# A change to a kernel

A Trainium2 kernel in Tile for eight cores. Each change is traced through the code before it is run; then its result is given, and at the end why.

## The reference

~~~python
import numpy as np
import jax
import jax.numpy as jnp
def _softmax(x, axis=-1):
    return jax.nn.softmax(x, axis=axis)
def _gelu(x):
    return jax.nn.gelu(x, approximate=True)
def _silu(x):
    return jax.nn.silu(x)
def _sigmoid(x):
    return jax.nn.sigmoid(x)
def _layernorm(x, axis=-1, eps=1e-05):
    m = jnp.mean(x, axis=axis, keepdims=True)
    v = jnp.var(x, axis=axis, keepdims=True)
    return (x - m) / jnp.sqrt(v + eps)
def _scatter_add(tgt, idx, src, axis=0):
    return tgt.at[idx].add(src)
def _segment_sum(src, seg, n):
    return jax.ops.segment_sum(src, seg, n)
kernel_name = 'mk_macaron_d1_jaxref_r8_3c8860'
def setup_float32(seed: int=0):
    np.random.seed(seed)
    _w = jnp.asarray
    def _L0_attn_setup():
        import jax, jax.numpy as jnp
        import numpy as np
        D_MODEL = 128
        NUM_HEADS = 16
        D_K = D_MODEL // NUM_HEADS
        B, S = (4, 256)
        key = jax.random.key(0)
        k1, k2, k3 = jax.random.split(key, 3)
        x = jax.random.normal(k1, (B, S, D_MODEL), dtype=jnp.float32)
        w_qkv = jax.random.normal(k2, (3, NUM_HEADS, D_K, D_MODEL), dtype=jnp.float32) / np.sqrt(D_MODEL)
        w_o = jax.random.normal(k3, (D_MODEL, D_MODEL), dtype=jnp.float32) / np.sqrt(D_MODEL)
        return {'x': x, 'w_qkv': w_qkv, 'w_o': w_o}
    _L0_attn_in = _L0_attn_setup()
    def _L0_ffn_setup():
        import jax, jax.numpy as jnp
        import numpy as np
        B, S, D, F, E = (4, 256, 128, 512, 8)
        key = jax.random.key(0)
        ks = jax.random.split(key, 7)
        s1 = 1.0 / np.sqrt(D)
        s2 = 1.0 / np.sqrt(F)
        x = jax.random.normal(ks[0], (B, S, D), dtype=jnp.float32)
        W1 = jax.random.uniform(ks[1], (E, D, F), jnp.float32, -s1, s1)
        b1 = jax.random.uniform(ks[2], (E, F), jnp.float32, -s1, s1)
        W2 = jax.random.uniform(ks[3], (E, F, D), jnp.float32, -s2, s2)
        b2 = jax.random.uniform(ks[4], (E, D), jnp.float32, -s2, s2)
        Wr = jax.random.uniform(ks[5], (D, E), jnp.float32, -s1, s1)
        br = jax.random.uniform(ks[6], (E,), jnp.float32, -s1, s1)
        return {'x': x, 'W1': W1, 'b1': b1, 'W2': W2, 'b2': b2, 'Wr': Wr, 'br': br}
    _L0_ffn_in = _L0_ffn_setup()
    _d = {'L0_attn_x': _L0_attn_in['x'], 'L0_attn_w_qkv': _L0_attn_in['w_qkv'], 'L0_attn_w_o': _L0_attn_in['w_o'], 'L0_ffn_W1': _L0_ffn_in['W1'], 'L0_ffn_b1': _L0_ffn_in['b1'], 'L0_ffn_W2': _L0_ffn_in['W2'], 'L0_ffn_b2': _L0_ffn_in['b2'], 'L0_ffn_Wr': _L0_ffn_in['Wr'], 'L0_ffn_br': _L0_ffn_in['br']}
    _x0 = _d['L0_attn_x']
    _d['L0_attn_x'] = jax.random.normal(jax.random.fold_in(jax.random.key(0), 1), (8, 512, 128), dtype=_x0.dtype)
    del _x0
    return _d
def reference_float32(L0_attn_x, L0_attn_w_qkv, L0_attn_w_o, L0_ffn_W1, L0_ffn_b1, L0_ffn_W2, L0_ffn_b2, L0_ffn_Wr, L0_ffn_br):
    def _L0_attn_ref(x, w_qkv, w_o):
        import jax, jax.numpy as jnp
        import numpy as np
        D_MODEL = 128
        NUM_HEADS = 16
        D_K = D_MODEL // NUM_HEADS
        B, S = (4, 256)
        seq_len = x.shape[-2]
        d_k = w_qkv.shape[-2]
        qkv = jnp.einsum('bsm,qhkm->qbhsk', x, w_qkv)
        Q, K, V = (qkv[0], qkv[1], qkv[2])
        scores = jnp.einsum('bhsk,bhtk->bhst', Q, K) / jnp.sqrt(jnp.asarray(d_k, x.dtype))
        causal = jnp.tril(jnp.ones((seq_len, seq_len), dtype=bool))
        scores = jnp.where(causal, scores, -jnp.inf)
        probs = jax.nn.softmax(scores, axis=-1)
        attn = jnp.einsum('bhst,bhtk->bhsk', probs, V)
        b, h, s, k = attn.shape
        attn_cat = jnp.transpose(attn, (0, 2, 1, 3)).reshape(b, s, h * k)
        return jnp.einsum('bsd,md->bsm', attn_cat, w_o)
    def _L0_ffn_ref(x, W1, b1, W2, b2, Wr, br):
        import jax, jax.numpy as jnp
        import numpy as np
        B, S, D, F, E = (4, 256, 128, 512, 8)
        b, s, d = x.shape
        e = Wr.shape[1]
        logits = x @ Wr + br
        idx = jnp.argmax(logits, axis=-1)
        probs = jax.nn.softmax(logits, axis=-1)
        gates = jnp.take_along_axis(probs, idx[..., None], axis=-1)[..., 0]
        xf = x.reshape(-1, d)
        idxf = idx.reshape(-1)
        gf = gates.reshape(-1)
        out = jnp.zeros_like(xf)
        for ei in range(e):
            h = jax.nn.gelu(xf @ W1[ei] + b1[ei], approximate=False)
            y = h @ W2[ei] + b2[ei]
            mask = (idxf == ei).astype(xf.dtype)
            out = out + y * (gf * mask)[:, None]
        return out.reshape(b, s, d)
    x = L0_attn_x
    x = x + 0.5 * _L0_ffn_ref(_layernorm(x, axis=-1), L0_ffn_W1, L0_ffn_b1, L0_ffn_W2, L0_ffn_b2, L0_ffn_Wr, L0_ffn_br)
    x = x + _L0_attn_ref(_layernorm(x, axis=-1), L0_attn_w_qkv, L0_attn_w_o)
    x = x + 0.5 * _L0_ffn_ref(_layernorm(x, axis=-1), L0_ffn_W1, L0_ffn_b1, L0_ffn_W2, L0_ffn_b2, L0_ffn_Wr, L0_ffn_br)
    return x
_drawn_inputs = setup_float32
def setup_float32(seed=0):
    import zlib
    import numpy as np
    out = dict(_drawn_inputs(seed))
    spreads = {}
    factors = {'L0_ffn_b1': 8.0, 'L0_ffn_b2': 8.0, 'L0_ffn_br': 4.507}
    for name, (base, spread) in spreads.items():
        noise = np.random.default_rng([zlib.crc32(name.encode()), seed]).standard_normal(out[name].shape)
        drawn = base * np.exp(spread * noise) if base else spread * noise
        out[name] = jnp.asarray(drawn.astype(out[name].dtype))
    for name, factor in factors.items():
        out[name] = (out[name] * factor).astype(out[name].dtype)
    return out
def setup_inputs():
    return {k: jnp.asarray(v).astype(jnp.bfloat16) for k, v in setup_float32(0).items()}
def reference(**inputs):
    out = reference_float32(**{k: v.astype(jnp.float32) for k, v in inputs.items()})
    return jax.tree.map(lambda v: v.astype(jnp.bfloat16), out)
~~~

## The kernel

This version passes the check below. Parts that the changes do not touch are left out, as marked.

~~~python
from collections import deque
from concourse import bass, mybir
from concourse.libnrt import PhysicalAddress, get_dma_mask_from_physical, logical_to_physical_core_id
from concourse.masks import make_identity
F32 = mybir.dt.float32
BF16 = mybir.dt.bfloat16
ACT = mybir.ActivationFunctionType
ALU = mybir.AluOpType
AX = mybir.AxisListType
CORES = 8
T, D, H, DK, E, F = 512, 128, 16, 8, 8, 512
NT = T // 128
EPS = 1e-5
EXP_SET = "natural_log_exp_and_others"
def input_shard_spec():
    return {"L0_attn_x": (("core_a", "core_b", "hbm"), None, None)}
def kernel(tc, ins, outs):
    nc = tc.nc
    out = outs[0]
    with (
        tc.sbuf_pool(name="const", bufs=1) as const,
        tc.sbuf_pool(name="work", bufs=2) as work,
# ... lines 23 to 26 left out
    ):
        every = [const.tile([128, CORES, 2, D], BF16, name=f"every{i}") for i in range(2)]
        w1_sb = [const.tile([D, 4, 128, 4], BF16, name=f"w1_sb{i}") for i in range(2)]
# ... lines 30 to 32 left out
        wr_sb = const.tile([D, E], BF16, name="wr_sb")
        wr_raw = const.tile([D, E], BF16, name="wr_raw")
# ... lines 35 to 37 left out
        ident = const.tile([128, 128], BF16, name="ident")
        make_identity(nc, ident[:])
        drop = const.tile([128, 128], BF16, name="drop")
        nc.gpsimd.affine_select(out=drop[:], in_=ident[:], compare_op=ALU.is_ge, fill=-1.0, base=126,
                                pattern=[[0, 128]], channel_multiplier=-1)
# ... lines 43 to 74 left out
def body(tc, ins, const, work, act, spare, ident, drop, w1_sb, wr_sb, wr_raw, send):
# ... lines 76 to 78 left out
    HT = 256
    x_bf = const.tile([128, 2, 2, D], BF16, name="x_bf")
    w1_last = const.tile([128, E - 4, F], BF16, name="w1_last")
    w1_raw = const.tile([D, E, F], BF16, name="w1_raw")
    w2_sb = const.tile([128, E, 4, D], BF16, name="w2_sb")
    def load_x(i):
        nc.sync.dma_start(out=x_bf[:, i, :, :],
                          in_=x[0, i * HT:(i + 1) * HT, :].rearrange("(p j) d -> p j d", j=2))
    def load_w1(es):
        nc.sync.dma_start(out=w1_raw[:, es, :], in_=W1[es, :, :].rearrange("e d f -> d e f"))
    def load_w2(es):
        nc.sync.dma_start(out=w2_sb[:, es, :, :], in_=W2[es, :, :].rearrange("e (p g) d -> p e g d", p=128))
    def load_last(es):
        n = es.stop - es.start
        nc.sync.dma_start(out=w1_last[:, es.start - 4:es.stop - 4, :],
                          in_=W1[es, D - 1, :].unsqueeze(0).broadcast_to([128, n, F]))
# ... lines 95 to 107 left out
    wqkv_rows = const.tile([128, 3, D], BF16, name="wqkv_rows")
    nc.sync.dma_start(out=wqkv_rows[:], in_=wqkv[:, :, :, :].rearrange("q h k m -> (h k) q m"))
    wo_rows = const.tile([D, D], BF16, name="wo_rows")
    nc.sync.dma_start(out=wo_rows[:], in_=wo[:, :])
    b2_sb = const.tile([128, D], BF16, name="b2_sb")
    nc.vector.memset(b2_sb[:], 0.0)
    nc.sync.dma_start(out=b2_sb[0:E, :], in_=b2[:, :])
    gate_pad = [const.tile([128, 2, 128], BF16, name=f"gate_pad{i}") for i in range(2)]
    gate_turn = [0]
    zeros = const.tile([128, 512], BF16, name="zeros")
    nc.vector.memset(zeros[:].bitcast(mybir.dt.uint32), 0)
    eps_t = const.tile([128, 1], F32, name="eps_t")
    nc.vector.memset(eps_t[:], EPS)
    xf = [const.tile([128, 2, D], BF16, name=f"xf{i}") for i in range(4)]
    for t in xf:
        nc.vector.memset(t[:, :, D - 1:D], 1.0)
    order = const.tile([128, 2, E], F32, name="order")
    for e in range(E):
        nc.vector.memset(order[:, :, e], float(E - e))
    mhalf = const.tile([128, 2], F32, name="mhalf")
# ... lines 128 to 130 left out
    ones = const.tile([128, 128], BF16, name="ones")
    hmask = const.tile([128, H, HT], BF16, name="hmask")
    v = const.tile([128, NT, H, DK + 1], BF16, name="v")
    nc.gpsimd.memset(ones[:], 1.0)
    nc.gpsimd.memset(v[:, :, :, DK:DK + 1], 1.0)
    def build_hmask(c):
        part = hmask[:, 4 * c:4 * c + 4, :]
        nc.gpsimd.affine_select(out=part, in_=ones[:, 0:4].unsqueeze(2).broadcast_to([128, 4, HT]),
                                compare_op=ALU.is_ge, fill=0.0, base=-4 * DK * c,
                                pattern=[[-DK, 4], [0, HT]], channel_multiplier=1)
        nc.gpsimd.affine_select(out=part, in_=part, compare_op=ALU.is_ge, fill=0.0, base=4 * DK * c + DK - 1,
                                pattern=[[DK, 4], [0, HT]], channel_multiplier=-1)
    wqkv_t = const.tile([D, 3, D], BF16, name="wqkv_t")
    wo_t = const.tile([D, D], BF16, name="wo_t")
    q_t = [const.tile([128, HT], BF16, name=f"q_t{i}") for i in range(2)]
    qm = [const.tile([128, H, HT], BF16, name=f"qm{i}") for i in range(2)]
    k_t = [const.tile([128, HT], BF16, name=f"k_t{i}") for i in range(2)]
    class Half:
        pass
    halves = [Half(), Half()]
    final = [const.tile([128, 2, D], BF16, name=f"final{i}") for i in range(2)]
    with (
        tc.psum_pool(name="big", bufs=2) as big,
        tc.psum_pool(name="pso", bufs=1) as pso,
        tc.psum_pool(name="psy", bufs=3) as psy,
    ):
        pool = [work, act]
        def new_py():
            if pool[0] is spare:
                return big.tile([128, 4, HT], F32, name="big")[:, 0:2, :].rearrange("p a (b c) -> p a b c", b=2)
            return psy.tile([128, 2, 2, D], F32, name="py")[:]
        def new_flat():
            return new_py().rearrange("p a b c -> p (a b c)")
        own = [True]
        def new_side():
            if pool[0] is spare or not own[0]:
                return new_py()
            return pso.tile([128, 2, 2, D], F32, name="po")[:]
        def ln_stats(st, src):
            stats = pool[0].tile([128, 2, 6], F32, name="stats")
            st.mv = pool[0].tile([128, 2, 2], F32, name="mv")
            for j in range(2):
                nc.vector.bn_stats(stats[:, j, :], src[j])
            for j in range(2):
                nc.vector.bn_aggr(st.mv[:, j, :], stats[:, j, :])
        def ln_rstd(st, by_exp):
            st.rstd = pool[0].tile([128, 2], F32, name="rstd")
            if by_exp:
                lnv = pool[0].tile([128, 2], F32, name="lnv")
                nc.scalar.activation(lnv[:], st.mv[:, :, 1], ACT.Ln, bias=eps_t[:])
                nc.scalar.activation(st.rstd[:], lnv[:], ACT.Exp, scale=-0.5)
            else:
                nc.vector.tensor_scalar(st.rstd[:], st.mv[:, :, 1], EPS, None, op0=ALU.add)
                nc.gpsimd.tensor_tensor(st.rstd[:], st.rstd[:], mhalf[:], op=ALU.pow)
        def ln_apply(st, src, dst):
            st.xn = dst
            w = D if dst is None else D - 1
            if dst is None:
                st.xn = pool[0].tile([128, 2, D], BF16, name="xn")
            for j in range(2):
                nc.vector.tensor_scalar(st.xn[:, j, 0:w], src[j][:, 0:w], st.mv[:, j, 0:1], st.rstd[:, j:j + 1],
                                        op0=ALU.subtract, op1=ALU.mult)
        def ln_transpose(st):
            st.pt = pt = new_side().rearrange("p a b c -> p (a b c)")[:, 0:128].bitcast(BF16)
            for j in range(2):
                nc.tensor.transpose(pt[:, j * 128:(j + 1) * 128], st.xn[:, j, :], ident[:])
        def ln_evacuate(st, natural=False, on_act=False):
            pt = st.pt
            st.xnt = pool[0].tile([D, HT], BF16, name="xnt", bufs=4)
            if natural:
                (nc.scalar.copy if on_act else nc.vector.tensor_copy)(st.xnt[:].rearrange("d (p j) -> d j p", j=2),
                                      pt.rearrange("d (j p) -> d j p", j=2))
            else:
                nc.vector.tensor_copy(st.xnt[:], pt)
        def route_logits(st):
            st.pl = pl = new_side().rearrange("p a b c -> p (a b c)")[:, 0:2 * E].rearrange("p (j e) -> p j e", j=2)
            for j in range(2):
                nc.tensor.matmul(pl[:, j, :], st.xnt[:, j * 128:(j + 1) * 128], wr_sb[:], start=True, stop=True)
        def route_max(st):
            st.mx = pool[0].tile([128, 2], F32, name="mx")
            st.lm = pool[0].tile([128, 2, E], F32, name="lm")
            return [
                lambda: nc.vector.tensor_reduce(st.mx[:], st.pl, axis=AX.X, op=ALU.max),
                lambda: nc.vector.tensor_tensor(st.lm[:], st.pl, st.mx[:].unsqueeze(2).broadcast_to([128, 2, E]),
                                                op=ALU.subtract),
            ]
        def route_exp(st, by_tanh):
            st.ex = pool[0].tile([128, 2, E], F32, name="ex")
            if by_tanh:
                nc.scalar.activation(st.ex[:], st.lm[:], ACT.Tanh, scale=0.5)
            else:
                nc.scalar.activation(st.ex[:], st.lm[:], ACT.Exp)
        def route_gate(st, by_tanh):
            st.tw = pool[0].tile([128, 2, E], F32, name="tw")
            st.tm = pool[0].tile([128, 2], F32, name="tm")
            den = pool[0].tile([128, 2, E], F32, name="den")
            sm = pool[0].tile([128, 2], F32, name="sm")
            gt = pool[0].tile([128, 2], F32, name="gt")
            st.gate = pool[0].tile([128, 2, E], F32, name="gate")
            st.gp = gate_pad[gate_turn[0] % 2]
            gate_turn[0] += 1
            top = [
                lambda: nc.vector.scalar_tensor_tensor(st.tw[:], st.lm[:], 0.0, order[:], op0=ALU.is_ge, op1=ALU.mult),
                lambda: nc.vector.tensor_reduce(st.tm[:], st.tw[:], axis=AX.X, op=ALU.max),
                lambda: nc.vector.tensor_tensor(st.tw[:], st.tw[:], st.tm[:].unsqueeze(2).broadcast_to([128, 2, E]),
                                                op=ALU.is_equal),
            ]
            exp = [
                lambda: nc.vector.tensor_scalar(den[:], st.ex[:], -1.0, 1.0, op0=ALU.mult, op1=ALU.add),
                lambda: nc.vector.reciprocal(den[:], den[:]),
                lambda: nc.vector.scalar_tensor_tensor(st.ex[:], st.ex[:], 1.0, den[:], op0=ALU.add, op1=ALU.mult),
            ] if by_tanh else []
            exp += [
                lambda: nc.vector.tensor_reduce(sm[:], st.ex[:], axis=AX.X, op=ALU.add),
                lambda: nc.vector.reciprocal(gt[:], sm[:]),
            ]
            last = [
                lambda: nc.vector.scalar_tensor_tensor(st.gate[:], st.tw[:], 0.5,
                                                       gt[:].unsqueeze(2).broadcast_to([128, 2, E]),
                                                       op0=ALU.mult, op1=ALU.mult),
                lambda: nc.vector.tensor_copy(st.gp[:, :, 0:E], st.gate[:]),
            ]
            both = []
            for n in range(max(len(top), len(exp))):
                both += top[n:n + 1] + exp[n:n + 1]
            return both + last
        small = deque()
        def run(ops):
            for op in ops:
                op()
        def fill(n):
            while small and n:
                small.popleft()()
                n -= 1
        def gate_transpose(st):
            gp = st.gp
            st.pg = pg = new_side().rearrange("p a b c -> p (a b c)")[:, 0:128].bitcast(BF16)
            for j in range(2):
                nc.tensor.transpose(pg[:, j * 128:(j + 1) * 128], gp[:, j, :], ident[:])
        def gate_evacuate(st, on_act=False):
            st.gatet = pool[0].tile([128, HT], BF16, name="gatet")
            (nc.scalar.copy if on_act else nc.vector.tensor_copy)(st.gatet[:], st.pg)
        def route_bias(st):
            st.py = py = new_py()[:, 0, :, :]
            for j in range(2):
                nc.tensor.matmul(py[:, j, :], st.gatet[:, j * 128:(j + 1) * 128], b2_sb[:], start=True, stop=True)
        def add_bias(st):
            for j in range(2):
                nc.vector.tensor_tensor(st.acc[j][:], st.py[:, j, :], st.acc[j][:], op=ALU.add)
        def ffn_item(st, e, src, out=None):
            box = {}
            def front():
                ph = big.tile([128, 4, HT], F32, name="big")
                for b in range(4):
                    nc.tensor.matmul(ph[:, b, :], w1_sb[e % 2][:, e // 2, :, b], st.xnt[:], start=True, stop=True)
                ht = pool[1].tile([128, 4, HT], BF16, name="ht")
                nc.scalar.activation(ht[:], ph[:], ACT.Gelu)
                box["ht"] = ht
            def back():
                ht = box["ht"]
                box["py"] = py = new_py()[:, 0, :, :]
                for j in range(2):
                    for b in range(4):
                        nc.tensor.matmul(py[:, j, :], ht[:, b, j * 128:(j + 1) * 128], w2_sb[:, e, b, :],
                                         start=(b == 0), stop=(b == 3))
            def gather():
                py = box["py"]
                if e == 0:
                    st.acc = [pool[0].tile([128, D], F32, name=f"acc{j}", bufs=4) for j in range(2)]
                old = src() if e == 0 else acc_of(st)
                for j in range(2):
                    dst = out[j] if out is not None and e == E - 1 else st.acc[j][:]
                    nc.vector.scalar_tensor_tensor(dst, py[:, j, :], st.gate[:, j, e:e + 1], old[j],
                                                   op0=ALU.mult, op1=ALU.add)
                    fill(2)
            return front, back, gather
        def project_qk(st, i):
            pq = new_side().rearrange("p a b c -> p a (b c)")
            for q in range(2):
                nc.tensor.matmul(pq[:, q, :], wqkv_t[:, q, :], st.xnt[:], start=True, stop=True)
            st.pq = pq
        def evacuate_q(st, i):
            (nc.vector.tensor_copy if i else nc.scalar.copy)(q_t[i][:], st.pq[:, 0, :])
        def evacuate_k(st, i):
            (nc.vector.tensor_copy if i else nc.scalar.copy)(k_t[i][:], st.pq[:, 1, :])
        def project_v(st, i):
            pv = new_side()[:, 0, :, :]
            for j in range(2):
                nc.tensor.matmul(pv[:, j, :], st.xnt[:, j * 128:(j + 1) * 128], wqkv_t[:, 2, :], start=True, stop=True)
            st.pv = pv
        def evacuate_v(st, i):
            pv = st.pv
            nc.vector.tensor_copy(v[:, 2 * i:2 * i + 2, :, 0:DK], pv.rearrange("p j (h k) -> p j h k", k=DK))
        def head_masks(i, c):
            hs = slice(4 * c, 4 * c + 4)
            nc.vector.tensor_tensor(qm[i][:, hs, :], hmask[:, hs, :],
                                    q_t[i][:].unsqueeze(1).broadcast_to([128, 4, HT]), op=ALU.mult)
        def head_masks_pool(i, c):
            part = qm[i][:, 4 * c:4 * c + 4, :]
            nc.gpsimd.affine_select(out=part, in_=q_t[i][:].unsqueeze(1).broadcast_to([128, 4, HT]),
                                    compare_op=ALU.is_ge, fill=0.0, base=-4 * DK * c,
                                    pattern=[[-DK, 4], [0, HT]], channel_multiplier=1)
            nc.gpsimd.affine_select(out=part, in_=part, compare_op=ALU.is_ge, fill=0.0, base=4 * DK * c + DK - 1,
                                    pattern=[[DK, 4], [0, HT]], channel_multiplier=-1)
        def attn_items(i):
            st = halves[i]
            units = []
            if i == 0:
                wide = [[(h, 0, 0, 256) for h in range(4 * c, 4 * c + 4)] for c in range(4)]
                half = [[(h, 1, 128, 128) for h in range(8 * c, 8 * c + 8)] for c in range(2)]
                units = [wide[0], wide[1], half[0], wide[2], half[1], wide[3]]
            else:
                past = [[(h, tt, 0, 256) for h in (2 * c, 2 * c + 1) for tt in range(2)] for c in range(8)]
                wide = [[(h, 2, 0, 256) for h in range(4 * c, 4 * c + 4)] for c in range(4)]
                half = [[(h, 3, 128, 128) for h in range(8 * c, 8 * c + 8)] for c in range(2)]
                units = past[0:4] + half[0:1] + wide[0:2] + half[1:2] + wide[2:4] + past[4:8]
            ends = {(h, j): tt for chunk in units for h, tt, s0, _ in chunk for j in range(s0 // 128, 2)}
            st.po = None
            items = []
            for chunk in units:
                def front(chunk=chunk):
                    w = chunk[0][3]
                    sc = big.tile([128, 4, HT], F32, name="big")
                    flat = sc[:].rearrange("p a b -> p (a b)")
                    for n, (h, tt, s0, _) in enumerate(chunk):
                        nc.tensor.matmul(flat[:, n * w:(n + 1) * w], k_t[tt // 2][:, (tt % 2) * 128:(tt % 2) * 128 + 128],
                                         qm[i][:, h, s0:s0 + w], start=True, stop=True)
                    p = pool[1].tile([128, 4, HT], BF16, name="ht")
                    nc.scalar.activation(p[:], sc[:], ACT.Exp, scale=float(DK) ** -0.5)
                    if chunk[0][1] >= 2 * i:
                        n = len(chunk)
                        view = p[:].rearrange("p a b -> p (a b)").rearrange("p (n w) -> p n w", n=n)[:, :, 0:128]
                        nc.gpsimd.affine_select(out=view, in_=view, compare_op=ALU.is_ge, fill=0.0, base=0,
                                                pattern=[[0, n], [1, 128]], channel_multiplier=-1)
                    st.p[id(chunk)] = p
                def back(chunk=chunk):
                    w = chunk[0][3]
                    p = st.p.pop(id(chunk))[:].rearrange("p a b -> p (a b)")
                    if st.po is None:
                        st.po = pso.tile([128, 2, H, 16], F32, name="po")
                        st.first = True
                    for n, (h, tt, s0, _) in enumerate(chunk):
                        for j in range(s0 // 128, 2):
                            o = n * w + j * 128 - s0
                            nc.tensor.matmul(st.po[:, j, h, 0:DK + 1], p[:, o:o + 128], v[:, tt, h, :],
                                             start=st.first, stop=(tt == ends[h, j]), skip_group_check=True)
                            st.first = False
                st.p = getattr(st, "p", {})
                items.append((front, back, lambda: None))
            return items
        def attn_norm(st):
            st.po_sb = pool[0].tile([128, 2, H, DK + 1], F32, name="po_sb")
            nc.vector.tensor_copy(st.po_sb[:], st.po[:, :, :, 0:DK + 1])
            rec = pool[0].tile([128, 2, H], F32, name="rec")
            nc.vector.reciprocal(rec[:], st.po_sb[:, :, :, DK])
            st.at = pool[0].tile([128, 2, H, DK], BF16, name="at")
            nc.vector.tensor_tensor(st.at[:], st.po_sb[:, :, :, 0:DK],
                                    rec[:].unsqueeze(3).broadcast_to([128, 2, H, DK]), op=ALU.mult)
        def attn_transpose(st):
            st.pt = pt = new_flat()[:, 0:128].bitcast(BF16)
            for j in range(2):
                nc.tensor.transpose(pt[:, j * 128:(j + 1) * 128], st.at[:, j].rearrange("p h k -> p (h k)"), ident[:])
        def attn_evacuate(st, on_act=False):
            pt = st.pt
            st.att = pool[0].tile([128, HT], BF16, name="att")
            (nc.scalar.copy if on_act else nc.vector.tensor_copy)(st.att[:].rearrange("d (j p) -> d j p", j=2),
                                  pt.rearrange("d (p j) -> d j p", j=2))
        def attn_out(st):
            st.py = py = new_side()[:, 0, :, :]
            for j in range(2):
                nc.tensor.matmul(py[:, j, :], st.att[:, j * 128:(j + 1) * 128], wo_t[:], start=True, stop=True)
        def attn_residual(st):
            py = st.py
            st.x2 = [pool[0].tile([128, D], F32, name=f"x2{j}") for j in range(2)]
            for j in range(2):
                nc.vector.tensor_tensor(st.x2[j][:], py[:, j, :], st.acc[j][:], op=ALU.add)
        def acc_of(st):
            return [t[:] for t in st.acc]
        def x2_of(st):
            return [t[:] for t in st.x2]
        def fold(e):
            pw = new_flat()
            nc.tensor.matmul(pw, drop[:], w1_raw[:, e, :], start=True, stop=True)
            dst = w1_sb[e % 2][0:D - 1, e // 2, :, :].rearrange("d p g -> d (p g)")
            if e != 1:
                nc.vector.tensor_copy(dst, pw[0:D - 1, :])
            else:
                nc.scalar.copy(dst, pw[0:D - 1, :])
        def fold_late(e, engine):
            dst = w1_sb[e % 2][0:D - 1, e // 2, :, :].rearrange("d p g -> d (p g)")
            engine.tensor_tensor(dst, w1_raw[0:D - 1, e, :], w1_last[0:D - 1, e - 4, :], op=ALU.subtract)
        def fold_router():
            pr = new_flat()[:, 0:E]
            nc.tensor.matmul(pr, drop[:], wr_raw[:], start=True, stop=True)
            nc.vector.tensor_copy(wr_sb[0:D - 1, :], pr[0:D - 1, :])
        def attn_weights():
            pw = pso.tile([128, 2, H, 16], F32, name="po")
            flat = pw[:].rearrange("p a b c -> p (a b c)")[:, 0:256].bitcast(BF16)
            for q in range(3):
                nc.tensor.transpose(flat[:, q * 128:(q + 1) * 128], wqkv_rows[:, q, :], ident[:])
            nc.tensor.transpose(flat[:, 384:512], wo_rows[:], ident[:])
            halves[0].pw = flat
        def attn_weights_evacuate():
            flat = halves[0].pw
            nc.scalar.copy(wqkv_t[:].rearrange("m q k -> m (q k)"), flat[:, 0:384])
            nc.scalar.copy(wo_t[:], flat[:, 384:512])
        def keep_warm(n, warm):
            for _ in range(n):
                nc.tensor.matmul(warm, zeros[:, 0:128], zeros[:], start=True, stop=True)
        warm = pso.tile([128, 512], F32, name="po")
        x0 = [[x_bf[:, i, j, :] for j in range(2)] for i in range(2)]
        keep_warm(5, warm[:])
        ln_stats(halves[0], x0[0])
        ln_rstd(halves[0], True)
        nc.scalar.preload_act_table_set("gelu_and_others")
        ln_apply(halves[0], x0[0], xf[0])
        fold(0)
        keep_warm(1, warm[:])
        ln_transpose(halves[0])
        fold(1)
        ln_evacuate(halves[0])
        A, B = halves
        items = []
        side = {}
        items += [ffn_item(A, e, lambda: x0[0]) for e in range(E)]
        items += [ffn_item(B, e, lambda: x0[1]) for e in range(E)]
        n_a = len(items)
        items += attn_items(0)
        n_b = len(items)
        items += attn_items(1)
        n_c = len(items)
        A2, B2 = Half(), Half()
        items += [ffn_item(A2, e, lambda: x2_of(A), [final[0][:, j, :] for j in range(2)]) for e in range(E)]
        n_d = len(items)
        items += [ffn_item(B2, e, lambda: x2_of(B), [final[1][:, j, :] for j in range(2)]) for e in range(E)]
        def at(step, when, fn):
            side.setdefault((step, when), []).append(fn)
        def qkv_side(i, s):
            st = halves[i]
            w = "mid" if i else "post"
            at(s, w, lambda: ln_stats(st, acc_of(st)))
            at(s, w, lambda: ln_rstd(st, i == 1))
            if i == 0:
                s -= 1
                at(s + 3, "pre", lambda: ln_apply(st, acc_of(st), None))
                at(s + 3, "post", lambda: ln_transpose(st))
                at(s + 4, "pre", lambda: ln_evacuate(st, True, True))
                at(s + 4, "post", lambda: project_qk(st, i))
                at(s + 5, "pre", lambda: evacuate_q(st, i))
                at(s + 5, "pre", lambda: evacuate_k(st, i))
                for c in range(2):
                    at(s + 5, "post", lambda c=c: head_masks_pool(i, c + 2))
                    at(s + 5 + c, "post", lambda c=c: head_masks(i, c))
                at(s + 5, "post", lambda: project_v(st, i))
                at(s + 7, "post", lambda: evacuate_v(st, i))
            else:
                at(s + 1, "pre", lambda: ln_apply(st, acc_of(st), None))
                at(s + 1, "post", lambda: ln_transpose(st))
                at(s + 2, "pre", lambda: ln_evacuate(st, True))
                at(s + 2, "post", lambda: project_qk(st, i))
                at(s + 3, "pre", lambda: evacuate_q(st, i))
                at(s + 3, "pre", lambda: head_masks(i, 0))
                at(s + 3, "pre", lambda: evacuate_k(st, i))
                at(s + 3, "post", lambda: project_v(st, i))
                at(s + 4, "pre", lambda: head_masks(i, 1))
                at(s + 4, "pre", lambda: evacuate_v(st, i))
                at(s + 4, "post", lambda: head_masks(i, 2))
                at(s + 5, "post", lambda: head_masks(i, 3))
        def route_side(st, s, by_tanh, how):
            at(s, "mid" if how == "early" else "post", lambda: route_logits(st))
            if how == "early":
                at(s, "post", lambda: run(route_max(st)))
                at(s, "post", lambda: route_exp(st, by_tanh))
                at(s, "post", lambda: run(route_gate(st, by_tanh)))
                return
            if how == "between":
                at(s + 1, "pre", lambda: small.extend(route_max(st)))
                at(s + 1, "post", lambda: route_exp(st, by_tanh))
                at(s + 2, "pre", lambda: small.extend(route_gate(st, by_tanh)))
                return
            at(s + 1, "post", lambda: run(route_max(st)))
            at(s + 1, "post", lambda: route_exp(st, by_tanh))
            at(s + 2, "post", lambda: run(route_gate(st, by_tanh)))
        def post_side(st, st2, s, i):
            at(s, "pre", lambda: attn_norm(st))
            if i == 0:
                s += 1
            at(s, "post", lambda: attn_transpose(st))
            at(s + 1, "pre", lambda: attn_evacuate(st, i == 1))
            at(s + 1, "post", lambda: attn_out(st))
            at(s + 2, "pre", lambda: attn_residual(st))
            at(s + 2, "pre", lambda: ln_stats(st2, x2_of(st)))
            at(s + 2, "post", lambda: ln_rstd(st2, False))
            at(s + 4, "pre", lambda: ln_apply(st2, x2_of(st), xf[2 + i]))
            at(s + 4, "post", lambda: ln_transpose(st2))
            at(s + 5, "pre", lambda: ln_evacuate(st2))
            route_side(st2, s + 5, i == 1, "between" if i else "late")
        def bias_side(st, s):
            at(s, "post", lambda: gate_transpose(st))
            at(s + 1, "pre", lambda: gate_evacuate(st, st is B or st is A2))
            at(s + 1, "post", lambda: route_bias(st))
            at(s + 2, "pre", lambda: add_bias(st))
# ... lines 533 to 542 left out
        for e in range(4, E - 1):
            at(max(0, e - 5), "post", lambda e=e: fold_late(e, nc.gpsimd))
        at(4, "pre", lambda: fold_late(E - 1, nc.vector))
        at(4, "pre", lambda: ln_rstd(B, False))
        at(9, "post", attn_weights)
        at(10, "post", attn_weights_evacuate)
        bias_side(A, 5)
        route_side(B, 7, True, "between")
        qkv_side(0, 11)
        at(11, "post", lambda: build_hmask(3))
        at(11, "pre", lambda: fill(-1))
        bias_side(B, 12)
        qkv_side(1, n_a + 1)
        post_side(A, A2, n_b + 3, 0)
        at(n_c + 1, "post", lambda: keep_warm(3, new_flat()))
        bias_side(A2, n_c + 5)
        post_side(B, B2, n_c + 2, 1)
        at(n_d + 3, "pre", lambda: fill(-1))
        bias_side(B2, n_d + 4)
        flag_i = const.tile([1, 2], mybir.dt.int32, name="flag_i")
        box = {}
        def check_range(st, i):
            den = st.po_sb[:, :, :, DK]
            lim = work.tile([128, 2, H], F32, name="lim")
            nc.vector.tensor_scalar(lim[:], den, 1e-20, 1e20, op0=ALU.max, op1=ALU.min)
            nc.vector.tensor_tensor(lim[:], lim[:], den, op=ALU.not_equal)
            st.bad = work.tile([128, 1], BF16, name="badcol")
            nc.vector.tensor_reduce(st.bad[:], lim[:].rearrange("p a b -> p (a b)"), axis=AX.X, op=ALU.max)
        def sum_flag(st, i):
            st.pf = new_flat()[:, 0:1]
            nc.tensor.matmul(st.pf, ones[:], st.bad[:], start=True, stop=True)
        def set_flag(st, i):
            nc.vector.tensor_copy(flag_i[:, i:i + 1], st.pf[0:1, :])
        def load_flag(i):
            box[i] = nc.values_load(flag_i[0:1, i:i + 1], min_val=0, max_val=128)
        def exact_attention(st, i):
            w = (i + 1) * HT
            st.po = spare.tile([128, 2, H, 16], F32, name="po")
            with tc.For_i(0, H) as h:
                for j in range(2):
# ... lines 583 to 587 left out
                    ss = spare.tile([128, 2 * HT], F32, name="ss")
# ... lines 589 to 591 left out
                    mx = spare.tile([128, 1], F32, name="rowmax")
                    nc.vector.tensor_reduce(mx[:], ss[:, 0:w], axis=AX.X, op=ALU.max)
                    nc.vector.tensor_scalar(ss[:, 0:w], ss[:, 0:w], mx[:], None, op0=ALU.subtract)
                    p = spare.tile([128, 2 * HT], BF16, name="pe")
# ... lines 596 to 600 left out
                    pts = spare.tile([128, 2 * HT], BF16, name="pts")
                    nc.vector.tensor_copy(pts[:, 0:nt * 128], pp[:, 0:nt * 128])
                    pv = new_flat()[:, 0:DK + 1]
                    for tt in range(nt):
                        nc.tensor.matmul(pv, pts[:, tt * 128:(tt + 1) * 128],
                                         v[:, tt, bass.ds(h, 1), :].rearrange("p a b -> p (a b)"),
                                         start=(tt == 0), stop=(tt == nt - 1))
                    nc.vector.tensor_copy(st.po[:, j, bass.ds(h, 1), 0:DK + 1].rearrange("p a b -> p (a b)"), pv)
        def exact_ffn(st, src, i):
            st.acc = [spare.tile([128, D], F32, name=f"acc{j}") for j in range(2)]
            for j in range(2):
                nc.vector.tensor_copy(st.acc[j][:], src[j])
            with tc.For_i(0, 4) as e2:
                for o in range(2):
                    ph = big.tile([128, 4, HT], F32, name="big")
                    for b in range(4):
                        nc.tensor.matmul(ph[:, b, :],
                                         w1_sb[o][:, bass.ds(e2, 1), :, b].rearrange("p a b -> p (a b)"),
                                         st.xnt[:], start=True, stop=True)
                    ht = spare.tile([128, 4, HT], BF16, name="ht")
                    nc.scalar.activation(ht[:], ph[:], ACT.Gelu)
                    py = new_py()[:, 0, :, :]
                    for j in range(2):
                        for b in range(4):
                            nc.tensor.matmul(py[:, j, :], ht[:, b, j * 128:(j + 1) * 128],
                                             w2_pairs[:, bass.ds(e2, 1), o, b, :].rearrange("p a b -> p (a b)"),
                                             start=(b == 0), stop=(b == 3))
                    for j in range(2):
                        col = spare.tile([128, 1], F32, name="col")
                        nc.vector.tensor_copy(
                            col[:], st.gate[:].rearrange("p j (a o) -> p j a o", o=2)[:, j, bass.ds(e2, 1), o])
                        nc.vector.scalar_tensor_tensor(st.acc[j][:], py[:, j, :], col[:], st.acc[j][:],
                                                       op0=ALU.mult, op1=ALU.add)
            gate_transpose(st)
# ... lines 635 to 640 left out
        def fallback(i):
            with tc.If(box[i] > 0):
# ... lines 643 to 662 left out
                if i == 0:
                    for dst, src in ((A2.xnt, st2.xnt), (A2.gate, st2.gate), (A2.gp, st2.gp),
                                     (A.x2[0], st.x2[0]), (A.x2[1], st.x2[1])):
                        nc.vector.tensor_copy(dst[:], src[:])
                else:
                    exact_ffn(st2, x2_of(st), i)
                pool[:] = [work, act]
        for i, (st, b) in enumerate(((A, n_b + 3), (B, n_c + 2))):
            at(b + 1, "post", lambda st=st, i=i: check_range(st, i))
            at(b + 3, "post", lambda st=st, i=i: sum_flag(st, i))
            at(b + 4, "pre", lambda st=st, i=i: set_flag(st, i))
        at(n_c - 2, "post", lambda: load_flag(0))
        at(n_c, "pre", lambda: fallback(0))
        at(n_d + 3, "pre", lambda: send(0, final[0]))
        at(n_d + 4, "pre", lambda: load_flag(1))
        backs = {}
        for n in range(len(items)):
            lag = 3 if n_a <= n < n_c - 4 else 2
            backs.setdefault(n + 4 if n == n_b else n + lag, []).append(n)
        tables = {n_a: EXP_SET, n_c: "gelu_and_others"}
        for s in range(len(items) + 2):
            own[0] = s < n_a + 1 or s > n_c + 2
            if s in tables:
                nc.scalar.preload_act_table_set(tables[s])
            for fn in side.get((s, "pre"), []):
                fn()
            turn = n_a <= s <= n_a + 1
            if s < len(items) and not turn:
                items[s][0]()
            for n in backs.get(s, []):
                items[n][1]()
            if s >= 3:
                items[s - 3][2]()
            if s - 2 in (n_a - 1, n_d + E - 1):
                items[s - 2][2]()
                items[s - 2] = items[s - 2][:2] + (lambda: None,)
# ... lines 699 to 707 left out
~~~

## The check

Each version is built for the chip and then run in the instruction-level simulator with its race detector on. The run must end, and the outputs must be finite and agree with the reference within bounds. A version can fail by a data race, a semaphore race, a deadlock, NaN or inf, wrong values, a read of memory that it has not written, or a refusal by the build. The simulator fills memory that was never written with NaN and refuses most reads of bytes that still belong to an earlier tile. Tile gives a tile its slot at its first write; tiles of one tag take their slots in the order in which the code first writes them, while other ready work may be reordered; a deadlock over slots is found when the kernel is built.

## Change 1, to the kernel above

~~~diff
--- before.py
+++ after.py
@@ -150,22 +150,29 @@
     halves = [Half(), Half()]
     final = [const.tile([128, 2, D], BF16, name=f"final{i}") for i in range(2)]
     with (
-        tc.psum_pool(name="big", bufs=2) as big,
-        tc.psum_pool(name="pso", bufs=1) as pso,
-        tc.psum_pool(name="psy", bufs=3) as psy,
+        tc.psum_pool(name="psum", bufs=1) as psum,
     ):
         pool = [work, act]
+        banks = psum.tile([128, 8, 512], F32, name="banks")
+        pso = banks[:, 7, :]
+        free = [[2, 5, 6]]
+        turns = [0, 0]
+        def new_big(n):
+            turns[0] += 1
+            b = 3 * (turns[0] % 2)
+            return banks[:, b:b + 3, :].rearrange("p a b -> p (a b)")[:, 0:n * HT]
         def new_py():
             if pool[0] is spare:
-                return big.tile([128, 4, HT], F32, name="big")[:, 0:2, :].rearrange("p a (b c) -> p a b c", b=2)
-            return psy.tile([128, 2, 2, D], F32, name="py")[:]
+                return new_big(2).rearrange("p (a b c) -> p a b c", a=2, b=2)
+            turns[1] += 1
+            return banks[:, free[0][turns[1] % len(free[0])], :].rearrange("p (a b c) -> p a b c", a=2, b=2)
         def new_flat():
             return new_py().rearrange("p a b c -> p (a b c)")
         own = [True]
         def new_side():
             if pool[0] is spare or not own[0]:
                 return new_py()
-            return pso.tile([128, 2, 2, D], F32, name="po")[:]
+            return pso.rearrange("p (a b c) -> p a b c", a=2, b=2)
         def ln_stats(st, src):
             stats = pool[0].tile([128, 2, 6], F32, name="stats")
             st.mv = pool[0].tile([128, 2, 2], F32, name="mv")
@@ -280,11 +287,11 @@
         def ffn_item(st, e, src, out=None):
             box = {}
             def front():
-                ph = big.tile([128, 4, HT], F32, name="big")
+                ph = new_big(4).rearrange("p (a b) -> p a b", a=4)
                 for b in range(4):
                     nc.tensor.matmul(ph[:, b, :], w1_sb[e % 2][:, e // 2, :, b], st.xnt[:], start=True, stop=True)
                 ht = pool[1].tile([128, 4, HT], BF16, name="ht")
-                nc.scalar.activation(ht[:], ph[:], ACT.Gelu)
+                nc.scalar.activation(ht[:], ph, ACT.Gelu)
                 box["ht"] = ht
             def back():
                 ht = box["ht"]
@@ -335,47 +342,45 @@
         def attn_items(i):
             st = halves[i]
             units = []
-            if i == 0:
-                wide = [[(h, 0, 0, 256) for h in range(4 * c, 4 * c + 4)] for c in range(4)]
-                half = [[(h, 1, 128, 128) for h in range(8 * c, 8 * c + 8)] for c in range(2)]
-                units = [wide[0], wide[1], half[0], wide[2], half[1], wide[3]]
-            else:
-                past = [[(h, tt, 0, 256) for h in (2 * c, 2 * c + 1) for tt in range(2)] for c in range(8)]
-                wide = [[(h, 2, 0, 256) for h in range(4 * c, 4 * c + 4)] for c in range(4)]
-                half = [[(h, 3, 128, 128) for h in range(8 * c, 8 * c + 8)] for c in range(2)]
-                units = past[0:4] + half[0:1] + wide[0:2] + half[1:2] + wide[2:4] + past[4:8]
+            w0, w1 = HT, HT // 2
+            diag = [[(h, 2 * i, 0, w0) for h in range(4 * c, 4 * c + 4)]
+                    + [(h, 2 * i + 1, 128, w1) for h in range(4 * c, 4 * c + 4)] for c in range(4)]
+            past = [(h, tt, 0, w0) for h in range(H) for tt in range(2 * i)]
+            past = [past[n:n + 6] for n in range(0, len(past), 6)]
+            units = diag if i == 0 else past[0:2] + diag[0:2] + past[2:3] + diag[2:4] + past[3:6]
             ends = {(h, j): tt for chunk in units for h, tt, s0, _ in chunk for j in range(s0 // 128, 2)}
             st.po = None
+            st.p = {}
             items = []
             for chunk in units:
-                def front(chunk=chunk):
-                    w = chunk[0][3]
-                    sc = big.tile([128, 4, HT], F32, name="big")
-                    flat = sc[:].rearrange("p a b -> p (a b)")
-                    for n, (h, tt, s0, _) in enumerate(chunk):
-                        nc.tensor.matmul(flat[:, n * w:(n + 1) * w], k_t[tt // 2][:, (tt % 2) * 128:(tt % 2) * 128 + 128],
+                width = sum(w for _, _, _, w in chunk)
+                def front(chunk=chunk, width=width):
+                    sc = new_big(width // HT)
+                    o = 0
+                    for h, tt, s0, w in chunk:
+                        nc.tensor.matmul(sc[:, o:o + w], k_t[tt // 2][:, (tt % 2) * 128:(tt % 2) * 128 + 128],
                                          qm[i][:, h, s0:s0 + w], start=True, stop=True)
-                    p = pool[1].tile([128, 4, HT], BF16, name="ht")
-                    nc.scalar.activation(p[:], sc[:], ACT.Exp, scale=float(DK) ** -0.5)
+                        o += w
+                    p = pool[1].tile([128, 6 * HT], BF16, name="pexp")
+                    nc.scalar.activation(p[:, 0:width], sc, ACT.Exp, scale=float(DK) ** -0.5)
                     if chunk[0][1] >= 2 * i:
-                        n = len(chunk)
-                        view = p[:].rearrange("p a b -> p (a b)").rearrange("p (n w) -> p n w", n=n)[:, :, 0:128]
-                        nc.gpsimd.affine_select(out=view, in_=view, compare_op=ALU.is_ge, fill=0.0, base=0,
-                                                pattern=[[0, n], [1, 128]], channel_multiplier=-1)
+                        for o, w in ((0, w0), (4 * w0, w1)):
+                            view = p[:, o:o + 4 * w].rearrange("p (n w) -> p n w", n=4)[:, :, 0:128]
+                            nc.gpsimd.affine_select(out=view, in_=view, compare_op=ALU.is_ge, fill=0.0, base=0,
+                                                    pattern=[[0, 4], [1, 128]], channel_multiplier=-1)
                     st.p[id(chunk)] = p
                 def back(chunk=chunk):
-                    w = chunk[0][3]
-                    p = st.p.pop(id(chunk))[:].rearrange("p a b -> p (a b)")
+                    p = st.p.pop(id(chunk))
                     if st.po is None:
-                        st.po = pso.tile([128, 2, H, 16], F32, name="po")
+                        st.po = pso.rearrange("p (a b c) -> p a b c", a=2, b=H)
                         st.first = True
-                    for n, (h, tt, s0, _) in enumerate(chunk):
+                    o = 0
+                    for h, tt, s0, w in chunk:
                         for j in range(s0 // 128, 2):
-                            o = n * w + j * 128 - s0
                             nc.tensor.matmul(st.po[:, j, h, 0:DK + 1], p[:, o:o + 128], v[:, tt, h, :],
                                              start=st.first, stop=(tt == ends[h, j]), skip_group_check=True)
                             st.first = False
-                st.p = getattr(st, "p", {})
+                            o += 128
                 items.append((front, back, lambda: None))
             return items
         def attn_norm(st):
@@ -424,8 +429,7 @@
             nc.tensor.matmul(pr, drop[:], wr_raw[:], start=True, stop=True)
             nc.vector.tensor_copy(wr_sb[0:D - 1, :], pr[0:D - 1, :])
         def attn_weights():
-            pw = pso.tile([128, 2, H, 16], F32, name="po")
-            flat = pw[:].rearrange("p a b c -> p (a b c)")[:, 0:256].bitcast(BF16)
+            flat = pso[:, 0:256].bitcast(BF16)
             for q in range(3):
                 nc.tensor.transpose(flat[:, q * 128:(q + 1) * 128], wqkv_rows[:, q, :], ident[:])
             nc.tensor.transpose(flat[:, 384:512], wo_rows[:], ident[:])
@@ -437,15 +441,14 @@
         def keep_warm(n, warm):
             for _ in range(n):
                 nc.tensor.matmul(warm, zeros[:, 0:128], zeros[:], start=True, stop=True)
-        warm = pso.tile([128, 512], F32, name="po")
         x0 = [[x_bf[:, i, j, :] for j in range(2)] for i in range(2)]
-        keep_warm(5, warm[:])
+        keep_warm(5, pso)
         ln_stats(halves[0], x0[0])
         ln_rstd(halves[0], True)
         nc.scalar.preload_act_table_set("gelu_and_others")
         ln_apply(halves[0], x0[0], xf[0])
         fold(0)
-        keep_warm(1, warm[:])
+        keep_warm(1, pso)
         ln_transpose(halves[0])
         fold(1)
         ln_evacuate(halves[0])
@@ -485,17 +488,17 @@
                 at(s + 7, "post", lambda: evacuate_v(st, i))
             else:
                 at(s + 1, "pre", lambda: ln_apply(st, acc_of(st), None))
-                at(s + 1, "post", lambda: ln_transpose(st))
-                at(s + 2, "pre", lambda: ln_evacuate(st, True))
-                at(s + 2, "post", lambda: project_qk(st, i))
-                at(s + 3, "pre", lambda: evacuate_q(st, i))
-                at(s + 3, "pre", lambda: head_masks(i, 0))
-                at(s + 3, "pre", lambda: evacuate_k(st, i))
-                at(s + 3, "post", lambda: project_v(st, i))
-                at(s + 4, "pre", lambda: head_masks(i, 1))
-                at(s + 4, "pre", lambda: evacuate_v(st, i))
-                at(s + 4, "post", lambda: head_masks(i, 2))
-                at(s + 5, "post", lambda: head_masks(i, 3))
+                at(s + 1, "mid", lambda: ln_transpose(st))
+                at(s + 1, "mid", lambda: ln_evacuate(st, True))
+                at(s + 1, "post", lambda: project_qk(st, i))
+                at(s + 2, "pre", lambda: evacuate_q(st, i))
+                at(s + 2, "pre", lambda: head_masks(i, 0))
+                at(s + 2, "pre", lambda: evacuate_k(st, i))
+                at(s + 2, "post", lambda: project_v(st, i))
+                at(s + 3, "pre", lambda: head_masks(i, 1))
+                at(s + 3, "pre", lambda: evacuate_v(st, i))
+                at(s + 3, "post", lambda: head_masks(i, 2))
+                at(s + 4, "post", lambda: head_masks(i, 3))
         def route_side(st, s, by_tanh, how):
             at(s, "mid" if how == "early" else "post", lambda: route_logits(st))
             if how == "early":
@@ -508,13 +511,11 @@
                 at(s + 1, "post", lambda: route_exp(st, by_tanh))
                 at(s + 2, "pre", lambda: small.extend(route_gate(st, by_tanh)))
                 return
-            at(s + 1, "post", lambda: run(route_max(st)))
+            at(s + 1, "pre", lambda: run(route_max(st)))
             at(s + 1, "post", lambda: route_exp(st, by_tanh))
-            at(s + 2, "post", lambda: run(route_gate(st, by_tanh)))
+            at(s + 1, "post", lambda: run(route_gate(st, by_tanh)))
         def post_side(st, st2, s, i):
             at(s, "pre", lambda: attn_norm(st))
-            if i == 0:
-                s += 1
             at(s, "post", lambda: attn_transpose(st))
             at(s + 1, "pre", lambda: attn_evacuate(st, i == 1))
             at(s + 1, "post", lambda: attn_out(st))
@@ -554,6 +555,8 @@
         bias_side(B, 12)
         qkv_side(1, n_a + 1)
         post_side(A, A2, n_b + 3, 0)
+        at(n_a + 1, "post", lambda: keep_warm(2, new_flat()))
+        at(n_a + 2, "mid", lambda: keep_warm(1, new_flat()))
         at(n_c + 1, "post", lambda: keep_warm(3, new_flat()))
         bias_side(A2, n_c + 5)
         post_side(B, B2, n_c + 2, 1)
@@ -612,13 +615,13 @@
                 nc.vector.tensor_copy(st.acc[j][:], src[j])
             with tc.For_i(0, 4) as e2:
                 for o in range(2):
-                    ph = big.tile([128, 4, HT], F32, name="big")
+                    ph = new_big(4).rearrange("p (a b) -> p a b", a=4)
                     for b in range(4):
                         nc.tensor.matmul(ph[:, b, :],
                                          w1_sb[o][:, bass.ds(e2, 1), :, b].rearrange("p a b -> p (a b)"),
                                          st.xnt[:], start=True, stop=True)
                     ht = spare.tile([128, 4, HT], BF16, name="ht")
-                    nc.scalar.activation(ht[:], ph[:], ACT.Gelu)
+                    nc.scalar.activation(ht[:], ph, ACT.Gelu)
                     py = new_py()[:, 0, :, :]
                     for j in range(2):
                         for b in range(4):
@@ -677,11 +680,12 @@
         at(n_d + 4, "pre", lambda: load_flag(1))
         backs = {}
         for n in range(len(items)):
-            lag = 3 if n_a <= n < n_c - 4 else 2
+            lag = 3 if n_a <= n <= n_c - 4 else 2
             backs.setdefault(n + 4 if n == n_b else n + lag, []).append(n)
         tables = {n_a: EXP_SET, n_c: "gelu_and_others"}
         for s in range(len(items) + 2):
             own[0] = s < n_a + 1 or s > n_c + 2
+            free[0] = [6, 7] if n_a <= s <= n_a + 1 else [6] if n_a + 1 < s < n_c else [2, 5, 6]
             if s in tables:
                 nc.scalar.preload_act_table_set(tables[s])
             for fn in side.get((s, "pre"), []):
~~~

### Trace

1. Hunks, in order.
- Pools: `big` (2 x 4 KiB), `pso` (1 bank) and `psy` (3 banks) become one PSUM tile `banks` [128, 8, 512] F32. `new_big` takes banks 0-2 or 3-5, `new_py` rotates over `free[0]`, and `pso` is bank 7.
- `ffn_item`: `ph` comes from `new_big(4)`.
- `attn_items`: new chunking, up to 1536 columns per chunk, new tag `pexp` (3072 B per buffer), offsets kept by a running `o`.
- `attn_weights`, `warm`: views of bank 7.
- `qkv_side` for i=1: one step earlier, partly in "mid".
- `route_side` "late" and `post_side` for i=0: earlier.
- `keep_warm` at n_a+1 and n_a+2.
- `exact_ffn`: `new_big(4)`.
- Lag: `n <= n_c - 4`. `free[0]` is set per step.

2. PSUM space. The tile is 8 x 512 x 4 = 16 KiB per partition, all eight banks, which equals the PSUM size that the Trainium skill gives. The old sum was 4 + 1 + 3 = 8 banks. No other PSUM pool is printed. Closed.

3. Meaning of the change. Before, each `new_py` or `new_side` call made a tile of its own, and a later tile waited for a slot. Now the calls return views of one tile, so accesses are ordered as the code writes them. A view that is reused before its last read in code order loses its data without any race. Every view therefore needs its last read before the next write of its bytes, in code order.

4. Step numbers. There are 8 + 8 FFN items, so n_a = 16. For i=0 there are 4 diagonal units, so n_b = 20. For i=1, `past` has 32 entries cut into 6, 6, 6, 6, 6, 2; the units number 2+2+1+2+3 = 10, so n_c = 30. Then n_d = 38 and there are 46 items.

5. Chunk arithmetic. A diagonal chunk is 4 x 256 + 4 x 128 = 1536 columns. The matmul offsets are 0, 256, 512, 768, then 1024, 1152, 1280, 1408; none crosses a 512-column bank. A past chunk uses multiples of 256, and its last chunk is 512 wide, `new_big(2)`. In `back`, `o += 128` runs once per j: twice for a 256-wide entry and once for a 128-wide one, so it stays in step with `front`. The masks cover columns 0:1024 as four of 256 with the first 128 masked, then 1024:1536 as four of 128. Both fit the causal tiles. Closed.

6. `new_big` lifetime. `front` writes `sc` or `ph` and its activation reads it in the same call, so no later `new_big` can come between in code order. Banks 2 and 5 are shared with `new_py` only while FFN fronts use two banks (0-1, 3-4). For 17 < s < 30, `free` is `[6]`. Closed for big.

7. Output bank of attention. Backs of items 16-19 fall at 19, 20, 21, 22 (lag 3). `attn_norm(A)` is at n_b+3 = 23 "pre". Item 20 has its back at 24, so half B's first `start` follows the read. Item 26 has its back at 29, 27 at 29, 28 at 30 and 29 at 31; `attn_norm(B)` is at 32 "pre". Closed.

8. The FFN rotation. `back(n)` takes a bank at step n+2 and `gather(n)` reads it at n+3, after `back(n+1)`. With three banks, at most one extra allocation may fall in between. `route_bias(A)` at 6 "post" is one, read at 7 "pre". At 13 "post" `route_bias(B)` is one, read at 14 "pre". Lines 533 to 542 are left out and may add folds; nothing is claimed of them. The printed calls close.

9. Bank 7 up to step 15, as `new_side` while `own[0]` holds (s < 17). `route_logits(B)` is at 7 "post"; `route_max` is put in `small` at 8 "pre" and both ops are run by the four `fill` pops of the gather at 8. `attn_weights` at 9 "post" is evacuated at 10 "post". `gate_transpose(B)` at 12 "post" is read at 13 "pre". `qkv_side(0, 11)` sets `s -= 1`, giving 10: `ln_transpose` 13 "post", evacuated 14 "pre"; `project_qk` 14 "post", evacuated 15 "pre"; `project_v` 15 "post". All close except the last, which has not yet been read.

10. When is `pv` read? The line is `at(s + 7, "post", lambda: evacuate_v(st, i))` with s = 10, so at step 17 "post". `project_v` took `pv = new_side()[:, 0, :, :]` at step 15, where `own[0]` is true: the first 256 columns of bank 7. The view must survive steps 16 and 17.

11. Who writes bank 7 in steps 16 and 17? The new line reads `free[0] = [6, 7] if n_a <= s <= n_a + 1`. At s = 16, `for n in backs.get(s, [])` runs `back(14)`, which calls `new_py()`. At s = 17 it runs `back(15)`, which calls it again. `turns[1]` grows by one per call and is taken modulo 2, so any two consecutive calls in these steps land on 6 and 7 in some order. If a left-out line added a call between them, that call and its neighbours would still alternate, so bank 7 is hit either way.

12. Does that write come before the read in code order? Both backs stand in printed lines after the "pre" loop; no "post" runs before them in the step. `evacuate_v` is "post" of 17, later than `back(14)` at 16 and `back(15)` at 17. So the matmuls `py[:, j, :]` with `py = new_py()[:, 0, :, :]` overwrite exactly the same 256 columns with expert 6's or 7's FFN output of half B. The first b has `start=True`, so the old V is replaced, not added to.

13. Effect. `evacuate_v` copies the FFN product into `v[:, 0:2, :, 0:DK]`. These are the values for key tiles 0 and 1, read by all four units of half A and by the `past` units of half B. The accesses are ordered and the bytes written, so neither a race nor an unwritten read follows. The product is finite; the denominators come from the ones column and stay right, so the range flag does not rescue it. Attention adds to the residual at full weight, so the error is large.

14. Remaining places. Half B: `ln_transpose` 18 "mid" in bank 6 with its evacuation queued before `keep_warm` in the same "mid"; `project_qk` 18 "post", read 19 "pre"; `project_v` 19 "post", read 20 "pre". Half A's tail: transpose 23/24, `attn_out` 24/25, `sum_flag` 26/27, `ln_transpose` 27/28, `route_logits` 28 "post" read 29 "pre". Each uses bank 6 alone and is read before the next write. `pexp` peaks at about five live tiles, as `ht` did; the bufs of `act` are left out, so its space is not summed.

15. Weighing. The overwrite of `pv` in bank 7 is certain in every schedule, since it lies in the code order itself. Nothing printed fails earlier at build. The forecast is wrong, finite values.

Verdict before the run: it gives wrong values (chance of passing: 5 in 100).

### Result

The version gave wrong values.

~~~text
AssertionError: relative error 2.663569e-01 > 2e-2
assert 0.26635688422199605 < 0.02
~~~

## Trying a fix

Steps 10 to 13 found it: `back(14)` or `back(15)` overwrites `pv` in bank 7, giving 0.266 against 2e-2. Evacuate at 16 "pre". Same slip: `back(14)` could take bank 6 before `gather(13)` reads it, depending on left-out calls; fixed banks prevent that.

~~~diff
--- before.py
+++ after.py
@@ -486,5 +486,5 @@
                     at(s + 5 + c, "post", lambda c=c: head_masks(i, c))
                 at(s + 5, "post", lambda: project_v(st, i))
-                at(s + 7, "post", lambda: evacuate_v(st, i))
+                at(s + 6, "pre", lambda: evacuate_v(st, i))
             else:
                 at(s + 1, "pre", lambda: ln_apply(st, acc_of(st), None))
@@ -686,5 +686,5 @@
         for s in range(len(items) + 2):
             own[0] = s < n_a + 1 or s > n_c + 2
-            free[0] = [6, 7] if n_a <= s <= n_a + 1 else [6] if n_a + 1 < s < n_c else [2, 5, 6]
+            free[0] = [7] if s == n_a else [6] if n_a < s < n_c else [2, 5, 6]
             if s in tables:
                 nc.scalar.preload_act_table_set(tables[s])
~~~

`pv` is written at 15 "post" and read at 16 "pre", before bank 7 is reused. Then `back(14)` holds bank 7 and `back(15)` bank 6 until both gathers at 17; `back(13)` lies in 2, 5 or 6 and is read at 16. No space is added. The remaining risk is a left-out call that keeps a view in bank 6 or 7 over these steps, or another fault hidden by the large error. A pass is likely. Chance of passing: 88 in 100.

The patched version passed the check.

The pass confirms that `pv` must be copied out before bank 7 is reused. It does not show that `back(14)` ever took item 13's bank: that parity rests on left-out calls, and the second hunk was not tested alone. The patch, not run on a chip, cures the fault. It gives `new_py` one fixed bank at step 16 and another at step 17 in place of the alternation by count, and puts the V copy ahead of step 16's gather.

## Why change 1 failed

The deciding rule comes from the code: views of one tile in one bank lose data when code order rewrites them before the last read. In the kernel before the change, `pso` and `psy` tiles were separate allocations, so `py` could not take `pv`'s bytes. A chip would be harmed too: the wrong order is the program's own.

The trace in hindsight. Steps 10 to 12 decided it. Step 8 is false for two items: "`gather(n)` reads it at n+3"; `if s - 2 in (n_a - 1, n_d + E - 1)` gathers items 15 and 45 at n+2, steps 17 and 47. The fault is unaffected. Step 8 also passes over the change of list at step 16: `back(14)` takes bank 6 or 7 there before item 13's gather reads its `py`, so "The printed calls close" holds only if that `py`, taken at step 15 from `[2, 5, 6]`, is in another bank. The patched version gives `back(14)` bank 7, so its pass does not tell which bank that was. Step 12 leaned on the unprinted "post" loop. Step 14's "about five live tiles, as `ht` did" left the `act` size open; the build of the patched version settles that for this check.

To carry over. When separate PSUM tiles become views of one tile, list for each view its write and its last read in code order, and check every step between them against the bank list in force at that step and against the fixed views of the same bank.
